# A change to a kernel

A Trainium2 kernel in raw Bass. Each change is traced through the code before it is run; then its result is given, and at the end why.

## The inputs

From the reference program:

~~~python
kernel_name = 'mk_adj_ffn_d1_adj_r2_af7ca8'
~~~

The reference program's inputs, by name, type and shape:

~~~text
x: float32 [16, 512, 128]
adj: int32 [16, 512, 512]
L0_gnn_W: float32 [128, 128]
L0_gnn_a: float32 [1, 256]
L0_ffn_Wr: float32 [128, 8]
L0_ffn_br: float32 [8]
L0_ffn_W1: float32 [8, 128, 256]
L0_ffn_b1: float32 [8, 256]
L0_ffn_W2: float32 [8, 256, 128]
L0_ffn_b2: float32 [8, 128]
L0_ffn_gamma: float32 [128]
L0_ffn_beta: float32 [128]
~~~

## The kernel

This version passes the check below. Parts that the changes do not touch are left out, as marked.

~~~python
from contextlib import ExitStack
import concourse.bass as bass
from concourse import mybir
F32 = mybir.dt.float32
BF16 = mybir.dt.bfloat16
I32 = mybir.dt.int32
U32 = mybir.dt.uint32
ALU = mybir.AluOpType
ACT = mybir.ActivationFunctionType
AX_X = mybir.AxisListType.X
P = 128
MASKED = float(2**53)
ALPHA = 0.2
LN_EPS = 1e-5
CAPACITY_FACTOR = 1.25
TOP_K = 2
KEEP_WARM = 6
def batch_at(half, n):
    h = half + n // 2
    return 2 * h + n % 2, h, n % 2
def gat_moe_kernel(nc, x, adj, gnn_w, gnn_a, w_router, b_router, w1, b1, w2, b2, gamma, beta, out):
    B, N, D = x.shape
    E, _, F = w1.shape
    T = N // P
    FC = F // P
    KC = TOP_K * FC
    WHX = D + 2
    BANK = 512
    assert D == P and N == BANK and T * T == 16 and B % 2 == 0 and B >= 8 and KC == 4
    capacity = float(-(-int(B * N * CAPACITY_FACTOR) // E))
    x_dram = x.rearrange("b (p t) d -> b p t d", t=T)
    out_dram = out.rearrange("b (p t) d -> b p t d", t=T)
    adj_dram = adj.rearrange("b (p t) j -> b p t j", t=T)
    with ExitStack() as ctx:
        def sb(name, shape, dt=F32):
            return ctx.enter_context(nc.sbuf_tensor(name, shape, dt))
        def psum(name, shape, dt=F32):
            return ctx.enter_context(nc.psum_tensor(name, shape, dt))
        def sem(name):
            return ctx.enter_context(nc.semaphore(name))
        x_all = sb("x_all", [P, B, T * D])
        x1b_all = sb("x1b_all", [P, B, T * D])
        x2t_all = sb("x2t_all", [P, B, N])
        x2_sum = sb("x2_sum", [P, B])
        ident = sb("ident", [P, P])
        ones = sb("ones", [P, P])
        minus_half = sb("minus_half", [P, T])
        gnn_w_sb = sb("gnn_w_sb", [P, D])
# ... lines 49 to 51 left out
        wh_weights = sb("wh_weights", [P, D + 1])
        dst_weights = sb("dst_weights", [P, P])
        beta_less_one = sb("beta_less_one", [P, D])
        gamma_bc = sb("gamma_bc", [P, D])
        adj_sb = [sb(f"adj_sb{i}", [P, T, N], I32) for i in range(2)]
        mask = sb("mask", [P, T, N], BF16)
        xn = sb("xn", [P, T, D])
# ... lines 59 to 88 left out
        wr_sb = sb("wr_sb", [P, E])
        br_sb = sb("br_sb", [B, E])
        b1_sb = sb("b1_sb", [E, F])
        b2_sb = sb("b2_sb", [E, D])
        expert_iota = sb("expert_iota", [B, E])
        r_logit = sb("r_logit", [B, E])
        r_scaled = sb("r_scaled", [B, E])
        r_exp = sb("r_exp", [B, E])
        r_weight = sb("r_weight", [B, E])
        r_scale = sb("r_scale", [B, E])
        r_s1 = sb("r_s1", [B, 4])
        r_s2 = sb("r_s2", [B, 4])
        top_val = sb("top_val", [B, 8])
        top_idx = sb("top_idx", [B, 8], U32)
        top_idxf = sb("top_idxf", [B, 8])
        top_w = sb("top_w", [B, 4])
        onehot = sb("onehot", [B, TOP_K, E])
        w_dense = sb("w_dense", [B, E])
        w_diag = sb("w_diag", [B, B, TOP_K])
        idx_diag = sb("idx_diag", [B, B, TOP_K])
        onehot_t = sb("onehot_t", [E, B, TOP_K])
        w_dense_t = sb("w_dense_t", [E, B])
        expert_row = sb("expert_row", [1, B * TOP_K], I32)
        gate_bc = sb("gate_bc", [P, B * TOP_K])
        b1_sel = sb("b1_sel", [P, FC, B * TOP_K])
        b2_mix = adj_sb[0][:].rearrange("p t n -> p (t n)").bitcast(F32).rearrange("p (b d) -> p b d", d=D)
        w1s = [sb(f"w1s{i}", [P, TOP_K, F]) for i in range(2)]
        w2r = [sb(f"w2r{i}", [P, TOP_K, FC, D]) for i in range(2)]
        w2s = [sb(f"w2s{i}", [P, TOP_K, FC, D]) for i in range(2)]
        hidden = [masked_dst, leaky]
        spare = [buf[:].rearrange("p t (u n) -> p (t u) n", u=N // P)[:, q * T:(q + 1) * T, :].rearrange("p t d -> p (t d)")
                 for buf in (logit, prob_t) for q in range(T)]
        x2b, zs, out_sb, zg = spare[0:2], spare[2:4], spare[4:6], spare[6]
        banks = psum("banks", [P, 8, BANK])
        tr_ps = banks[:, 0, :]
        dst_ps = banks[:, 1, :]
        wh_ps = banks[:, 2:4, :].rearrange("p b (u n) -> p (b u) n", u=2)
        lt_ps = [banks[:, 4, :], banks[:, 5, :]]
        av_ps = banks[:, 6:8, :].rearrange("p b (u n) -> p (b u) n", u=2)
        r_ps = banks[:, 0, :]
        r2_ps = banks[:, 1, :]
        b2_ps = banks[:, 4:8, :].rearrange("p b (u d) -> p (b u) d", d=D)
        hid_ps = [banks[:, i, :] for i in range(4)]
        y_ps = [banks[:, 4, :], banks[:, 5, :]]
        s_x = [sem("x_loaded0"), sem("x_loaded1")]
        s_adj = [sem("adj_loaded0"), sem("adj_loaded1")]
        s_gw = sem("gnn_weights_loaded")
        s_rw = sem("router_weights_loaded")
        s_gb = sem("gamma_beta_loaded")
        s_const = sem("pool_constants")
        s_ident = sem("identity_zeroed")
        s_dconst = sem("vector_constants")
        s_prep_ps = sem("gnn_weights_in_psum")
# ... lines 142 to 152 left out
        s_dst = sem("dst_in_psum")
        s_mask = sem("mask_ready")
        s_md = sem("masked_dst_ready")
        s_dch = sem("vector_chain")
# ... lines 157 to 162 left out
        s_inv = sem("inverse_sums_ready")
        s_hatt = sem("h_att_ready")
        s_hexp = sem("h_exp_ready")
        s_x1 = sem("x1_ready")
# ... lines 167 to 171 left out
        s_x2k = [sem("x2_kept0"), sem("x2_kept1")]
        s_rps = sem("router_psum")
        s_rdve = sem("router_vector")
        s_ract = sem("router_scalar")
        s_idx = sem("expert_row_ready")
# ... lines 177 to 179 left out
        s_hid_ps = sem("hidden_in_psum")
# ... lines 181 to 190 left out
        s_store = [sem("out_stored0"), sem("out_stored1")]
        def pipeline(engine, step, first, last, lead, lag):
            lo = first + lead + (first + lead) % 2
            hi = last - lag + 1
            hi -= hi % 2
            for i in range(first, lo):
                step(0, i)
            with engine.Fori(lo // 2, hi // 2) as half:
                step(half, 0)
                step(half, 1)
            for i in range(hi, last + 1):
                step(0, i)
        def in_range(half, n):
            return not isinstance(half, int) or 0 <= 2 * half + n < B
        s_met = {e.engine: sem(f"waits_met_{name}") for name, e in
                 (("sync", nc.sync), ("gpsimd", nc.gpsimd), ("vector", nc.vector))}
        router_steps = {}
        FIRST, LAST = -3, B + 1
        LEAD, LAG = 7, 5
        def waits_met(engine):
            engine.sem_inc(s_met[engine.engine], 1)
        block = ctx.enter_context(nc.Block())
        @block.sync
        def _(sp):
            def load_x(half, n):
                b, h, par = batch_at(half, n)
                if not isinstance(half, int) or b >= 2:
                    sp.wait_ge(s_x[par], 16 * h)
                    waits_met(sp)
                sp.dma_start(x_all[:, b, :].rearrange("p (t d) -> p t d", t=T), x_dram[b]).then_inc(s_x[par], 16)
            def load_adj(half, n):
                b, h, par = batch_at(half, n)
                if not isinstance(half, int) or b >= 2:
                    sp.wait_ge(s_mask, b - 1)
                    waits_met(sp)
                sp.dma_start(adj_sb[par][:], adj_dram[b]).then_inc(s_adj[par], 16)
            load_x(0, 0)
            sp.dma_start(gnn_w_sb[:], gnn_w).then_inc(s_gw, 16)
            sp.dma_start(a_src[:], gnn_a[0:1, 0:D].rearrange("a d -> d a")).then_inc(s_gw, 16)
            sp.dma_start(a_dst[:], gnn_a[0:1, D:2 * D].rearrange("a d -> d a")).then_inc(s_gw, 16)
            load_adj(0, 0)
            load_x(0, 1)
            load_adj(0, 1)
            sp.dma_start(beta_less_one[:], beta.rearrange("(a d) -> a d", a=1).to_broadcast([P, D])).then_inc(s_gb, 16)
            sp.dma_start(gamma_bc[:], gamma.rearrange("(a d) -> a d", a=1).to_broadcast([P, D])).then_inc(s_gb, 16)
            sp.dma_start(wr_sb[:], w_router).then_inc(s_rw, 16)
            sp.dma_start(br_sb[:], b_router.rearrange("(a e) -> a e", a=1).to_broadcast([B, E])).then_inc(s_rw, 16)
            sp.dma_start(b1_sb[:], b1).then_inc(s_rw, 16)
            sp.dma_start(b2_sb[:], b2).then_inc(s_rw, 16)
            load_x(0, 2)
            load_x(0, 3)
            def step(half, n):
                if in_range(half, n + 2) and not (isinstance(half, int) and 2 * half + n + 2 < 2):
                    load_adj(half, n + 2)
                if in_range(half, n + 4) and not (isinstance(half, int) and 2 * half + n + 4 < 4):
                    load_x(half, n + 4)
                if in_range(half, n - 2):
                    b, h, par = batch_at(half, n - 2)
                    sp.wait_ge(s_x2, T * b + T)
                    sp.wait_ge(s_x1, 2 * b + 2)
                    waits_met(sp)
                    sp.dma_start(x_all[:, b, :], x2s[par][:]).then_inc(s_x2k[par], 16)
            pipeline(sp, step, FIRST, LAST, LEAD, LAG)
            def load_experts(half, n):
                b, h, par = batch_at(half, n)
                e0 = sp.value_load(expert_row[0:1, bass.ds(b * TOP_K, 1)], min_val=0, max_val=E - 1)
                e1 = sp.value_load(expert_row[0:1, bass.ds(b * TOP_K + 1, 1)], min_val=0, max_val=E - 1)
                if not isinstance(half, int) or b >= 2:
                    sp.wait_ge(s_hid_ps, KC * (b - 1))
                    waits_met(sp)
                for k, e in enumerate((e0, e1)):
                    sp.dma_start(w1s[par][:, k, :], w1[e]).then_inc(s_w1[par], 16)
                if not isinstance(half, int) or b >= 2:
                    sp.wait_ge(s_w2, TOP_K * (b - 1))
                    waits_met(sp)
                for k, e in enumerate((e0, e1)):
# ... lines 267 to 270 left out
            def step2(half, n):
                if in_range(half, n + 1) and not (isinstance(half, int) and 2 * half + n + 1 < 2):
                    load_experts(half, n + 1)
            pipeline(sp, step2, 0, B - 2, 4, 1)
        @block.gpsimd
        def _(pool):
            count = [0]
            nc.gpsimd.memset(ident[:], 0.0).then_inc(s_ident, 1)
            pool.wait_ge(s_ident, 1)
            nc.gpsimd.affine_select(out=ident[:], in_=ident[:], compare_op=ALU.not_equal, fill=1.0, base=0,
                                    pattern=[[-1, P]], channel_multiplier=1).then_inc(s_const, 1)
            nc.gpsimd.memset(minus_half[:], -0.5).then_inc(s_const, 1)
            nc.gpsimd.iota(expert_iota[:], pattern=[[1, E]], base=0, channel_multiplier=0,
                           allow_small_or_imprecise_dtypes=True).then_inc(s_const, 1)
            pool.wait_ge(s_const, 3)
            def moments(bn, sums, rstd, chain, base, scaled_mean=None):
# ... lines 287 to 289 left out
                pool.wait_ge(chain, base + 2)
                nc.gpsimd.tensor_tensor(sums[:, 3, :], sums[:, 1, :], sums[:, 1, :], ALU.mult).then_inc(chain, 1)
                pool.wait_ge(chain, base + 4)
                waits_met(pool)
                nc.gpsimd.tensor_scalar(sums[:, 2, :], sums[:, 2, :], 1.0 / D, LN_EPS, ALU.mult, ALU.add).then_inc(chain, 1)
                nc.gpsimd.tensor_scalar(sums[:, 3, :], sums[:, 3, :], 0.25, 0.0, ALU.mult, ALU.add).then_inc(chain, 1)
                if scaled_mean is not None:
                    nc.gpsimd.tensor_scalar(scaled_mean, sums[:, 0, :], -0.5, 0.0, ALU.mult, ALU.add).then_inc(chain, 1)
                pool.wait_ge(chain, base + 6)
                nc.gpsimd.tensor_tensor(sums[:, 1, :], sums[:, 2, :], sums[:, 3, :], ALU.add).then_inc(chain, 1)
                pool.wait_ge(chain, base + (8 if scaled_mean is not None else 7))
                nc.gpsimd.tensor_tensor(rstd, sums[:, 1, :], minus_half[:], ALU.pow).then_inc(chain, 1)
            def norm1_scalars(half, n):
# ... lines 303 to 310 left out
                pool.wait_ge(s_pch1, base + 8)
                nc.gpsimd.tensor_tensor(mr1[:], sums1[:, 0, :], rstd1[par][:], ALU.mult).then_inc(s_pch1, 1)
                pool.wait_ge(s_pch1, base + 9)
                waits_met(pool)
                nc.gpsimd.tensor_scalar(nb1[par][:], mr1[:], -0.5, 0.0, ALU.mult, ALU.add).then_inc(s_rstd1, 2)
            def norm2(half, n):
                b, h, par = batch_at(half, n)
                base = 9 * b
                if isinstance(half, int) and b == 0:
                    pool.wait_ge(s_gb, 32)
                    nc.gpsimd.tensor_scalar(beta_less_one[:], beta_less_one[:], -1.0, 1.0, ALU.add,
                                            ALU.mult).then_inc(s_const, 1)
                    pool.wait_ge(s_const, 4)
                if not isinstance(half, int) or b >= 1:
# ... lines 325 to 332 left out
                for t in range(T):
                    tile = slice(t * D, (t + 1) * D)
                    nc.gpsimd.tensor_scalar(x2s[par][:, tile], x1s[par][:, tile], nm2[:, t:t + 1], rstd2[:, t:t + 1],
                                            ALU.add, ALU.mult).then_inc(s_x2, 1)
                nc.gpsimd.tensor_tensor(x1b_all[:, b, :].rearrange("p (t d) -> p t d", t=T),
                                        x1s[par][:].rearrange("p (t d) -> p t d", t=T),
                                        beta_less_one[:].unsqueeze(1).to_broadcast([P, T, D]), ALU.add).then_inc(s_x1b, 1)
            def step(half, n):
                if in_range(half, n - 2):
                    norm2(half, n - 2)
                if in_range(half, n + 3):
                    norm1_scalars(half, n + 3)
            pipeline(pool, step, FIRST, LAST, LEAD, LAG)
            def step2(half, n):
                if in_range(half, n):
                    b, h, par = batch_at(half, n)
                    if isinstance(half, int) and b == 0:
                        for q in range(2):
                            pool.wait_ge(s_x2k[q], 16 * (B // 2))
                        pool.wait_ge(s_b2mix, 1)
                    if not isinstance(half, int) or b >= 2:
                        pool.wait_ge(s_z, b - 1)
                    nc.gpsimd.tensor_tensor(x2b[par].rearrange("p (t d) -> p t d", t=T),
                                            x_all[:, b, :].rearrange("p (t d) -> p t d", t=T),
                                            b2_mix[:, b, :].unsqueeze(1).to_broadcast([P, T, D]), ALU.add).then_inc(s_x2b, 1)
                if in_range(half, n - 1):
                    b, h, par = batch_at(half, n - 1)
                    if not isinstance(half, int) or b >= 1:
                        pool.wait_ge(s_rstd3, b)
                    if not isinstance(half, int) or b >= 2:
                        pool.wait_ge(s_o, T * (b - 1))
                    pool.wait_ge(s_mv3, T * b + T)
                    waits_met(pool)
                    nc.gpsimd.tensor_scalar(veps3[:], mv3[par][:, :, 1], LN_EPS, 1.0, ALU.add, ALU.mult).then_inc(s_pch3, 1)
                    pool.wait_ge(s_pch3, b + 1)
                    nc.gpsimd.tensor_tensor(rstd3[par][:], veps3[:], minus_half[:], ALU.pow).then_inc(s_rstd3, 1)
            pipeline(pool, step2, 0, B, 4, 2)
        @block.vector
        def _(dve):
            nc.vector.memset(ones[:], 1.0).then_inc(s_dconst, 1)
            for i in range(2):
                nc.vector.memset(whx[i][:], 1.0).then_inc(s_dconst, 1)
            def stats1_waits(half, n):
                b, h, par = batch_at(half, n)
                dve.wait_ge(s_x[par], 16 * h + 16)
                if not isinstance(half, int) or b >= 2:
                    dve.wait_ge(s_rstd1, 2 * (b - 1))
            def stats1(half, n):
                b, h, par = batch_at(half, n)
                for t in range(T):
                    nc.vector.bn_stats(bn1[par][:, t, :], x_all[:, b, t * D:(t + 1) * D]).then_inc(s_bn1, 1)
            def mask_waits(half, n):
                b, h, par = batch_at(half, n)
                dve.wait_ge(s_adj[par], 16 * h + 16)
                if not isinstance(half, int) or b >= 1:
                    dve.wait_ge(s_md, T * b)
            def make_mask(half, n):
                b, h, par = batch_at(half, n)
                nc.vector.tensor_scalar(mask[:].rearrange("p t (c k) -> p t c k", c=T),
                                        adj_sb[par][:].rearrange("p t (k c) -> p t c k", c=T),
                                        0.0, -MASKED, ALU.is_le, ALU.mult).then_inc(s_mask, 1)
            def masked_max_waits(half, n):
                b, h, par = batch_at(half, n)
                dve.wait_ge(s_mask, b + 1)
                if not isinstance(half, int) or b >= 1:
                    dve.wait_ge(s_logit, T * b)
                    dve.wait_ge(s_leaky, T * b)
                    dve.wait_ge(s_dch, 4 * b)
                dve.wait_ge(s_dst, b + 1)
            def masked_max(half, n):
                for t in range(T):
                    nc.vector.tensor_tensor_reduce(out=masked_dst[:, t, :], in0=mask[:, t, :], in1=dst_ps, scale=1.0,
                                                   scalar=-3e38, op0=ALU.add, op1=ALU.max,
                                                   accum_out=dst_max[:, t:t + 1]).then_inc(s_md, 1)
            def row_bound(half, n):
                b, h, par = batch_at(half, n)
                dve.wait_ge(s_md, T * b + T)
                nc.vector.tensor_tensor(z_max[:], whx[par][:, :, 0], dst_max[:], ALU.add).then_inc(s_dch, 1)
            def row_maximum(half, n):
                b, h, par = batch_at(half, n)
                dve.wait_ge(s_dch, 4 * b + 1)
                nc.vector.scalar_tensor_tensor(out=row_max[:], in0=z_max[:], scalar=ALPHA, in1=z_max[:],
                                               op0=ALU.mult, op1=ALU.max).then_inc(s_dch, 1)
            def shifts(half, n):
                b, h, par = batch_at(half, n)
                src = whx[par][:, :, 0]
                dve.wait_ge(s_dch, 4 * b + 2)
                nc.vector.tensor_tensor(shift_pos[:], src, row_max[:], ALU.subtract).then_inc(s_dch, 1)
                nc.vector.scalar_tensor_tensor(out=shift_neg[:], in0=src, scalar=ALPHA, in1=row_max[:],
                                               op0=ALU.mult, op1=ALU.subtract).then_inc(s_dch, 1)
            def logits(half, n):
                b, h, par = batch_at(half, n)
                dve.wait_ge(s_dch, 4 * b + 4)
                for t in range(T):
                    dve.wait_ge(s_leaky, T * b + t + 1)
                    if not isinstance(half, int) or b >= 1:
                        dve.wait_ge(s_lt, T * (b - 1) + t + 1)
                    nc.vector.scalar_tensor_tensor(out=logit[:, t, :], in0=masked_dst[:, t, :],
                                                   scalar=shift_pos[:, t:t + 1], in1=leaky[:, t, :],
                                                   op0=ALU.add, op1=ALU.max).then_inc(s_logit, 1)
            def inverse_waits(half, n):
                b, h, par = batch_at(half, n)
                if not isinstance(half, int) or b >= 1:
                    dve.wait_ge(s_hatt, T * b)
                dve.wait_ge(s_av, T * b + T)
            def invert_sums(half, n):
                nc.vector.reciprocal(inv_sum[:], av_ps[:, :, D]).then_inc(s_inv, 1)
            def residual1_part(half, n):
                b, h, par = batch_at(half, n)
                dve.wait_ge(s_hatt, T * b + T)
                nc.vector.scalar_tensor_tensor(out=x1_part[:], in0=h_att[:].rearrange("p t d -> p (t d)"), scalar=0.0,
                                               in1=x_all[:, b, :], op0=ALU.max, op1=ALU.add).then_inc(s_x1, 1)
            def residual1(half, n):
                b, h, par = batch_at(half, n)
                dve.wait_ge(s_hexp, b + 1)
                dve.wait_ge(s_x1, 2 * b + 1)
                if not isinstance(half, int) or b >= 2:
                    dve.wait_ge(s_x1b, b - 1)
                    dve.wait_ge(s_bn2, T * (b - 1))
                nc.vector.scalar_tensor_tensor(out=x1s[par][:], in0=h_exp[:], scalar=1.0, in1=x1_part[:],
                                               op0=ALU.min, op1=ALU.add).then_inc(s_x1, 1)
            def stats2(half, n):
                b, h, par = batch_at(half, n)
                dve.wait_ge(s_x1, 2 * b + 2)
                if not isinstance(half, int) or b >= 2:
                    dve.wait_ge(s_x2, T * (b - 1))
                for t in range(T):
                    nc.vector.bn_stats(bn2[par][:, t, :], x1s[par][:, t * D:(t + 1) * D]).then_inc(s_bn2, 1)
            def step(half, n):
                if in_range(half, n):
                    masked_max(half, n)
                if in_range(half, n + 3):
                    stats1_waits(half, n + 3)
                if in_range(half, n):
                    dve.wait_ge(s_wh, batch_at(half, n)[0] + 1)
                if in_range(half, n + 1):
                    mask_waits(half, n + 1)
                if in_range(half, n):
                    row_bound(half, n)
                    row_maximum(half, n)
                if in_range(half, n + 3):
                    stats1(half, n + 3)
                if in_range(half, n):
                    shifts(half, n)
                if in_range(half, n + 1):
                    make_mask(half, n + 1)
                if in_range(half, n - 1):
                    inverse_waits(half, n - 1)
                    invert_sums(half, n - 1)
                if in_range(half, n):
                    logits(half, n)
                if in_range(half, n - 1):
                    residual1_part(half, n - 1)
                    residual1(half, n - 1)
                    stats2(half, n - 1)
                if in_range(half, n + 1):
                    masked_max_waits(half, n + 1)
                    waits_met(dve)
            pipeline(dve, step, FIRST, LAST, LEAD, LAG)
            rc = [0]
            def link(ins):
                rc[0] += 1
                ins.then_inc(s_rdve, 1)
                dve.wait_ge(s_rdve, rc[0])
            def row_softmax(src, dst, s, n_act):
                link(nc.vector.reduce_max(s[:, 0:1], src, AX_X))
                link(nc.vector.tensor_scalar(s[:, 1:2], s[:, 0:1], -1.0, None, ALU.mult))
                dve.wait_ge(s_ract, n_act)
                link(nc.vector.reduce_sum(s[:, 2:3], r_exp[:], AX_X))
                link(nc.vector.reciprocal(s[:, 3:4], s[:, 2:3]))
                link(nc.vector.tensor_scalar(dst, r_exp[:], s[:, 3:4], None, ALU.mult))
            dve.wait_ge(s_rw, 64)
            dve.wait_ge(s_rps, 1)
            link(nc.vector.scalar_tensor_tensor(out=r_logit[:], in0=r_ps[0:B, 0:E], scalar=1.0 / N, in1=br_sb[:],
                                                op0=ALU.mult, op1=ALU.add))
            row_softmax(r_logit[:], r_weight[:], r_s1, 1)
            dve.wait_ge(s_rps, 2)
            link(nc.vector.tensor_scalar(r_scale[:], r2_ps[0:B, 0:E], float(N), None, ALU.mult))
            link(nc.vector.reciprocal(r_scale[:], r_scale[:]))
            link(nc.vector.tensor_scalar(r_scale[:], r_scale[:], capacity, 1.0, ALU.mult, ALU.min))
            link(nc.vector.tensor_tensor(r_scaled[:], r_weight[:], r_scale[:], ALU.mult))
            row_softmax(r_scaled[:], r_weight[:], r_s2, 2)
            link(nc.vector.max(top_val[:], r_weight[:]))
            link(nc.vector.max_index(top_idx[:], top_val[:], r_weight[:]))
            link(nc.vector.tensor_copy(top_idxf[:], top_idx[:]))
            for k in range(TOP_K):
                link(nc.vector.tensor_scalar(idx_diag[:, :, k], ident[0:B, 0:B], top_idxf[:, k:k + 1], None, ALU.mult))
            router_steps["indexed"] = rc[0]
            link(nc.vector.tensor_tensor(top_w[:, 0:1], top_val[:, 1:2], top_val[:, 0:1], ALU.subtract))
            dve.wait_ge(s_rps, 3)
            nc.vector.tensor_copy(expert_row[:], r2_ps[0:1, 0:B * TOP_K]).then_inc(s_idx, 1)
            dve.wait_ge(s_ract, 3)
            link(nc.vector.tensor_scalar(top_w[:, 0:1], top_w[:, 1:2], 1.0, None, ALU.add))
            link(nc.vector.reciprocal(top_w[:, 2:3], top_w[:, 0:1]))
            link(nc.vector.tensor_tensor(top_w[:, 3:4], top_w[:, 2:3], top_w[:, 1:2], ALU.mult))
            for k in range(TOP_K):
                link(nc.vector.tensor_scalar(onehot[:, k, :], expert_iota[:], top_idxf[:, k:k + 1], None, ALU.is_equal))
                link(nc.vector.tensor_scalar(w_diag[:, :, k], ident[0:B, 0:B], top_w[:, 2 + k:3 + k], None, ALU.mult))
            link(nc.vector.tensor_scalar(w_dense[:], onehot[:, 0, :], top_w[:, 2:3], None, ALU.mult))
            link(nc.vector.scalar_tensor_tensor(out=w_dense[:], in0=onehot[:, 1, :], scalar=top_w[:, 3:4],
                                                in1=w_dense[:], op0=ALU.mult, op1=ALU.add))
            router_ready = rc[0]
            dve.wait_ge(s_rps, 4)
            for k in range(TOP_K):
                link(nc.vector.tensor_copy(onehot_t[:, :, k], r_ps[0:E, 16 * k:16 * k + B]))
            link(nc.vector.tensor_copy(w_dense_t[:], r_ps[0:E, 32:32 + B]))
            link(nc.vector.tensor_copy(gate_bc[:], r_ps[:, 64:64 + B * TOP_K]))
            transposed = rc[0]
            dve.wait_ge(s_rps, 5)
            link(nc.vector.tensor_copy(b1_sel[:], r2_ps[:, 64:64 + FC * B * TOP_K].rearrange("p (c n) -> p c n", c=FC)))
            router_steps["ready"], router_steps["transposed"], router_steps["selected"] = router_ready, transposed, rc[0]
            dve.wait_ge(s_rps, 6)
            nc.vector.tensor_copy(b2_mix[:], b2_ps).then_inc(s_b2mix, 1)
            def scale_w2(half, n):
                b, h, par = batch_at(half, n)
                dve.wait_ge(s_w2r[par], 32 * h + 32)
                if not isinstance(half, int) or b >= 2:
                    dve.wait_ge(s_y, b - 1)
                for k in range(TOP_K):
                    nc.vector.tensor_scalar(w2s[par][:, k], w2r[par][:, k], gate_bc[:, bass.ds(b * TOP_K + k, 1)], None,
                                            ALU.mult).then_inc(s_w2, 1)
            def stats3(half, n):
                b, h, par = batch_at(half, n)
                dve.wait_ge(s_y, b + 1)
                dve.wait_ge(s_x2b, b + 1)
                if not isinstance(half, int) or b >= 2:
                    dve.wait_ge(s_zg, T * (b - 1))
                nc.vector.tensor_tensor(zs[par], y_ps[par], x2b[par], ALU.add).then_inc(s_z, 1)
                dve.wait_ge(s_z, b + 1)
                if not isinstance(half, int) or b >= 1:
                    dve.wait_ge(s_mv3, T * b)
                if not isinstance(half, int) or b >= 2:
                    dve.wait_ge(s_rstd3, b - 1)
                for t in range(T):
                    nc.vector.bn_stats(bn3[:, t, :], zs[par][:, t * D:(t + 1) * D]).then_inc(s_bn3, 1)
                dve.wait_ge(s_bn3, T * b + T)
                waits_met(dve)
                for t in range(T):
                    nc.vector.bn_aggr(mv3[par][:, t, :], bn3[:, t, :]).then_inc(s_mv3, 1)
            def finish(half, n):
# ... lines 573 to 576 left out
                for t in range(T):
                    tile = slice(t * D, (t + 1) * D)
                    nc.vector.scalar_tensor_tensor(out=zg[:, tile], in0=zs[par][:, tile], scalar=mv3[par][:, t, 0:1],
                                                   in1=gamma_bc[:], op0=ALU.subtract, op1=ALU.mult).then_inc(s_zg, 1)
                dve.wait_ge(s_rstd3, b + 1)
                if not isinstance(half, int) or b >= 2:
                    dve.wait_ge(s_store[par], 16 * h)
                for t in range(T):
                    tile = slice(t * D, (t + 1) * D)
                    dve.wait_ge(s_zg, T * b + t + 1)
                    nc.vector.scalar_tensor_tensor(out=out_sb[par][:, tile], in0=zg[:, tile],
                                                   scalar=rstd3[par][:, t:t + 1],
                                                   in1=x1b_all[:, b, t * D:(t + 1) * D], op0=ALU.mult,
                                                   op1=ALU.add).then_inc(s_o, 1)
            dve.wait_ge(s_gb, 32)
            dve.wait_ge(s_x1b, B)
            def step2(half, n):
                if in_range(half, n + 1):
                    scale_w2(half, n + 1)
                if in_range(half, n - 1):
                    finish(half, n - 1)
                if in_range(half, n):
                    stats3(half, n)
# ... lines 600 to 602 left out
        def _(act):
            act.wait_ge(s_gw, 48)
            nc.scalar.copy(a_dst_wide[:], a_dst[:, 0:1].to_broadcast([P, P])).then_inc(s_prep, 1)
            act.wait_ge(s_prep_ps, 1)
            nc.scalar.copy(wh_weights[:, 0:D + 1], tr_ps[:, 0:D + 1]).then_inc(s_prep, 1)
            nc.scalar.copy(dst_weights[:], dst_ps[:, 0:P]).then_inc(s_prep, 1)
            def norm1(half, n):
                b, h, par = batch_at(half, n)
                act.wait_ge(s_rstd1, 2 * b + 2)
                if not isinstance(half, int) or b >= 1:
                    act.wait_ge(s_xt_ps, b)
                for t in range(T):
                    nc.scalar.activation(xn[:, t, :], x_all[:, b, t * D:(t + 1) * D], ACT.Identity,
                                         bias=nb1[par][:, t:t + 1], scale=rstd1[par][:, t:t + 1]).then_inc(s_xn, 1)
            def copy_xnt(half, n):
                b, h, par = batch_at(half, n)
                act.wait_ge(s_xt_ps, b + 1)
                if not isinstance(half, int) or b >= 1:
                    act.wait_ge(s_dst, b)
                nc.scalar.copy(xnt[:], tr_ps).then_inc(s_xt, 1)
            def copy_wh(half, n):
                b, h, par = batch_at(half, n)
                act.wait_ge(s_wh_ps, b + 1)
                if isinstance(half, int) and b < 2:
                    act.wait_ge(s_dconst, 3)
                if not isinstance(half, int) or b >= 2:
                    act.wait_ge(s_av, T * (b - 1))
                    act.wait_ge(s_dch, 4 * (b - 1))
                nc.scalar.copy(whx[par][:, :, 0:D + 1], wh_ps[:, :, 0:D + 1]).then_inc(s_wh, 1)
            def leaky_part(half, n, tiles):
                b, h, par = batch_at(half, n)
                if 0 in tiles:
                    act.wait_ge(s_dch, 4 * b + 4)
                    if not isinstance(half, int) or b >= 1:
                        act.wait_ge(s_logit, T * b)
                for t in tiles:
                    nc.scalar.activation(leaky[:, t, :], masked_dst[:, t, :], ACT.Identity,
                                         bias=shift_neg[:, t:t + 1], scale=ALPHA).then_inc(s_leaky, 1)
            def normalize(half, n):
                b, h, par = batch_at(half, n)
                act.wait_ge(s_inv, b + 1)
                if not isinstance(half, int) or b >= 1:
                    act.wait_ge(s_hexp, b)
                    act.wait_ge(s_x1, 2 * b)
                for t in range(T):
                    nc.scalar.activation(h_att[:, t, :], av_ps[:, t, 0:D], ACT.Copy,
                                         scale=inv_sum[:, t:t + 1]).then_inc(s_hatt, 1)
            def exp_h(half, n):
                b, h, par = batch_at(half, n)
                act.wait_ge(s_hatt, T * b + T)
                if not isinstance(half, int) or b >= 1:
                    act.wait_ge(s_x1, 2 * b)
                nc.scalar.activation(h_exp[:], h_att[:].rearrange("p t d -> p (t d)"), ACT.Exp).then_inc(s_hexp, 1)
            def probs(half, n, tiles):
                b, h, par = batch_at(half, n)
                for t in tiles:
                    act.wait_ge(s_lt, T * b + t + 1)
                    if not isinstance(half, int) or b >= 1:
                        act.wait_ge(s_av, T * (b - 1) + t + 1)
                    nc.scalar.activation(prob_t[:, t, :], lt_ps[t % 2], ACT.Exp).then_inc(s_prob, 1)
            def copy_x2t(half, n):
                b, h, par = batch_at(half, n)
                act.wait_ge(s_x2t_ps, b + 1)
                nc.scalar.activation(x2t_all[:, b, :], tr_ps, ACT.Copy,
                                     accum_out=x2_sum[:, bass.ds(b, 1)]).then_inc(s_x2t, 1)
            def step(half, n):
                if in_range(half, n):
                    leaky_part(half, n, range(0, 2))
                if in_range(half, n + 1):
                    copy_xnt(half, n + 1)
                if in_range(half, n):
                    leaky_part(half, n, range(2, T))
                if in_range(half, n - 1):
                    normalize(half, n - 1)
                if in_range(half, n):
                    probs(half, n, range(0, 1))
                if in_range(half, n - 1):
                    exp_h(half, n - 1)
                if in_range(half, n):
                    probs(half, n, range(1, 2))
                if in_range(half, n + 1):
                    copy_wh(half, n + 1)
                if in_range(half, n + 2):
                    norm1(half, n + 2)
                if in_range(half, n):
                    probs(half, n, range(2, T))
                if in_range(half, n - 2):
                    copy_x2t(half, n - 2)
            pipeline(act, step, FIRST, LAST, LEAD, LAG)
            act.wait_ge(s_rdve, 3)
            nc.scalar.activation(r_exp[:], r_logit[:], ACT.Exp, bias=r_s1[:, 1:2]).then_inc(s_ract, 1)
            act.wait_ge(s_rdve, 12)
            nc.scalar.activation(r_exp[:], r_scaled[:], ACT.Exp, bias=r_s2[:, 1:2]).then_inc(s_ract, 1)
            act.wait_ge(s_rdve, router_steps["indexed"] + 1)
            nc.scalar.activation(top_w[:, 1:2], top_w[:, 0:1], ACT.Exp).then_inc(s_ract, 1)
            act.wait_ge(s_ract, 3)
            nc.scalar.activation(r_exp[:], r_logit[:], ACT.Gelu).then_inc(s_ract, 1)
            act.wait_ge(s_rdve, router_steps["selected"])
            def step2(half, n):
                if in_range(half, n):
                    b, h, par = batch_at(half, n)
                    if not isinstance(half, int) or b >= 2:
                        act.wait_ge(s_y, b - 1)
                    for kc in range(KC):
                        k, c = kc // FC, kc % FC
                        act.wait_ge(s_hid_ps, KC * b + kc + 1)
                        nc.scalar.activation(hidden[par][:, kc, :], hid_ps[kc], ACT.Gelu,
                                             bias=b1_sel[:, c, bass.ds(b * TOP_K + k, 1)]).then_inc(s_hid, 1)
                if in_range(half, n - 2):
                    b, h, par = batch_at(half, n - 2)
                    act.wait_ge(s_o, T * b + T)
                    act.dma_start(out_dram[b], out_sb[par].rearrange("p (t d) -> p t d", t=T)).then_inc(s_store[par], 16)
            pipeline(act, step2, 0, B + 1, 4, 2)
            for par in range(2):
                act.wait_ge(s_store[par], 16 * (B // 2))
        @block.tensor
        def _(pe):
            pe.wait_ge(s_const, 1)
            pe.wait_ge(s_gw, 48)
            pe.wait_ge(s_prep, 1)
            nc.tensor.transpose(tr_ps[:, 1:D + 1], gnn_w_sb[:], ident[:])
            nc.tensor.matmul(tr_ps[:, 0:1], gnn_w_sb[:], a_src[:], start=True, stop=True)
            nc.tensor.matmul(dst_ps[:, 0:P], gnn_w_sb[:], a_dst_wide[:], start=True, stop=True).then_inc(s_prep_ps, 1)
            pe.wait_ge(s_prep, 3)
            def transpose_xn(half, n):
                b, h, par = batch_at(half, n)
                if in_range(half, n - 4):
                    pe.wait_ge(s_x2t, b - 3)
                if not isinstance(half, int) or b >= 1:
                    pe.wait_ge(s_xt, b)
                for t in range(T):
                    pe.wait_ge(s_xn, T * b + t + 1)
                    last = nc.tensor.transpose(tr_ps[:, t * P:(t + 1) * P], xn[:, t, :], ident[:])
                last.then_inc(s_xt_ps, 1)
            def project(half, n):
                b, h, par = batch_at(half, n)
                if not isinstance(half, int) or b >= 1:
                    pe.wait_ge(s_wh, b)
                for _ in range(KEEP_WARM):
                    nc.tensor.matmul(wh_ps[:, T - 1, 0:P], ident[:], dst_weights[:], start=True, stop=True)
                pe.wait_ge(s_xt, b + 1)
                for t in range(T):
                    last = nc.tensor.matmul(wh_ps[:, t, 0:D + 1], xnt[:, t * P:(t + 1) * P], wh_weights[:],
                                            start=True, stop=True)
                last.then_inc(s_wh_ps, 1)
                if not isinstance(half, int) or b >= 1:
                    pe.wait_ge(s_md, T * b)
                nc.tensor.matmul(dst_ps, dst_weights[:], xnt[:], start=True, stop=True).then_inc(s_dst, 1)
            def transpose_x2(half, n):
                b, h, par = batch_at(half, n)
                pe.wait_ge(s_x2, T * b + T)
                if in_range(half, n + 3):
                    pe.wait_ge(s_xt, b + 4)
                elif isinstance(half, int):
                    pe.wait_ge(s_xt, B)
                if not isinstance(half, int) or b >= 1:
                    pe.wait_ge(s_x2t, b)
                for t in range(T):
                    last = nc.tensor.transpose(tr_ps[:, t * P:(t + 1) * P], x2s[par][:, t * D:(t + 1) * D], ident[:])
                last.then_inc(s_x2t_ps, 1)
            def transpose_logits(half, n, t):
                b, h, par = batch_at(half, n)
                pe.wait_ge(s_logit, T * b + t + 1)
                if not isinstance(half, int) or T * b + t >= 2:
                    pe.wait_ge(s_prob, T * b + t - 1)
                for c in range(T):
                    last = nc.tensor.transpose(lt_ps[t % 2][:, c * P:(c + 1) * P], logit[:, t, c * P:(c + 1) * P],
                                               ident[:])
                last.then_inc(s_lt, 1)
            def attend(half, n, t):
                b, h, par = batch_at(half, n)
                pe.wait_ge(s_prob, T * b + t + 1)
                if t == 0:
                    pe.wait_ge(s_wh, b + 1)
                    if not isinstance(half, int) or b >= 1:
                        pe.wait_ge(s_hatt, T * b)
                for c in range(T):
                    last = nc.tensor.matmul(av_ps[:, t, 0:D + 1], prob_t[:, t, c * P:(c + 1) * P],
                                            whx[par][:, c, 1:WHX], start=(c == 0), stop=(c == T - 1))
                last.then_inc(s_av, 1)
            def step(half, n):
                if in_range(half, n + 1):
                    project(half, n + 1)
                if in_range(half, n):
                    transpose_logits(half, n, 0)
                    transpose_logits(half, n, 1)
                if in_range(half, n - 2):
                    transpose_x2(half, n - 2)
                if in_range(half, n):
                    for t in range(T):
                        if t + 2 < T:
                            transpose_logits(half, n, t + 2)
                        attend(half, n, t)
                if in_range(half, n + 2):
                    transpose_xn(half, n + 2)
            pipeline(pe, step, FIRST, LAST, LEAD, LAG)
            pe.wait_ge(s_x2t, B)
            pe.wait_ge(s_rw, 64)
            nc.tensor.matmul(r_ps[0:B, 0:E], x2_sum[:], wr_sb[:], start=True, stop=True).then_inc(s_rps, 1)
            pe.wait_ge(s_rdve, 6)
            nc.tensor.matmul(r2_ps[0:B, 0:E], ones[0:B, 0:B], r_weight[:], start=True, stop=True).then_inc(s_rps, 1)
            pe.wait_ge(s_rdve, router_steps["indexed"])
            nc.tensor.matmul(r2_ps[0:1, 0:B * TOP_K], ones[0:B, 0:1], idx_diag[:].rearrange("b c k -> b (c k)"),
                             start=True, stop=True).then_inc(s_rps, 1)
            pe.wait_ge(s_rdve, router_steps["ready"])
            for k in range(TOP_K):
                nc.tensor.transpose(r_ps[0:E, 16 * k:16 * k + B], onehot[:, k, :], ident[0:B, 0:B])
            nc.tensor.transpose(r_ps[0:E, 32:32 + B], w_dense[:], ident[0:B, 0:B])
            nc.tensor.matmul(r_ps[:, 64:64 + B * TOP_K], ones[0:B, :], w_diag[:].rearrange("b c k -> b (c k)"),
                             start=True, stop=True).then_inc(s_rps, 1)
            pe.wait_ge(s_rdve, router_steps["transposed"])
            oh = onehot_t[:].rearrange("e b k -> e (b k)")
            for c in range(FC):
                last = nc.tensor.matmul(r2_ps[:, 64 + c * B * TOP_K:64 + (c + 1) * B * TOP_K],
                                        b1_sb[:, c * P:(c + 1) * P], oh, start=True, stop=True)
            last.then_inc(s_rps, 1)
            pe.wait_ge(s_rdve, router_steps["selected"])
            def hidden_part(half, n):
                b, h, par = batch_at(half, n)
                pe.wait_ge(s_w1[par], 32 * h + 32)
                for kc in range(KC):
                    k, c = kc // FC, kc % FC
                    if not isinstance(half, int) or b >= 1:
                        pe.wait_ge(s_hid, KC * (b - 1) + kc + 1)
                    nc.tensor.matmul(hid_ps[kc], w1s[par][:, k, c * P:(c + 1) * P], x2t_all[:, b, :],
                                     start=True, stop=True).then_inc(s_hid_ps, 1)
            def out_part(half, n):
                b, h, par = batch_at(half, n)
                pe.wait_ge(s_hid, KC * b + KC)
                pe.wait_ge(s_w2, TOP_K * b + TOP_K)
                if isinstance(half, int) and b == 0:
                    pe.wait_ge(s_b2mix, 1)
                if not isinstance(half, int) or b >= 2:
                    pe.wait_ge(s_z, b - 1)
                for t in range(T):
                    for kc in range(KC):
                        last = nc.tensor.matmul(y_ps[par][:, t * D:(t + 1) * D], hidden[par][:, kc, t * P:(t + 1) * P],
                                                w2s[par][:, kc // FC, kc % FC, :], start=(kc == 0), stop=(kc == KC - 1))
                last.then_inc(s_y, 1)
            hidden_part(0, 0)
            pe.wait_ge(s_hatt, T * B)
            for b in range(B):
                last = nc.tensor.matmul(b2_ps[:, b, :], w_dense_t[:, b:b + 1].to_broadcast([E, P]), b2_sb[:],
                                        start=True, stop=True)
            last.then_inc(s_rps, 1)
            def step2(half, n):
                if in_range(half, n + 1):
                    hidden_part(half, n + 1)
                if in_range(half, n):
                    out_part(half, n)
            pipeline(pe, step2, 0, B - 1, 4, 2)
_INS = ['x', 'adj', 'L0_gnn_W', 'L0_gnn_a', 'L0_ffn_Wr', 'L0_ffn_br', 'L0_ffn_W1', 'L0_ffn_b1', 'L0_ffn_W2', 'L0_ffn_b2',
        'L0_ffn_gamma', 'L0_ffn_beta']
_OUTS = [((16, 512, 128), 'float32')]
def kernel(**inputs):
    import numpy as _np
    import concourse.bacc as _bacc
    from concourse import mybir as _mybir
    from concourse.bass_utils import run_bass_kernel_spmd as _run
    nc = _bacc.Bacc("TRN2", target_bir_lowering=False, num_devices=1)
    arrays, args = {}, []
    for name in _INS:
        a = _np.ascontiguousarray(inputs[name])
        arrays[f"in_{name}_dram"] = a
        args.append(nc.dram_tensor(f"in_{name}_dram", a.shape, _mybir.dt.from_np(a.dtype), kind="ExternalInput").ap())
    for i, (shape, dtype) in enumerate(_OUTS):
        dt = _mybir.dt.from_np(_np.dtype(dtype))
        args.append(nc.dram_tensor(f"out_{i}_dram", shape, dt, kind="ExternalOutput").ap())
    gat_moe_kernel(nc, *args)
# ... lines 872 to 874 left out
~~~

## The check

Each version is built for the chip and then run in the instruction-level simulator with its race detector on. The run must end, and the outputs must be finite and agree with the reference within bounds. A version can fail by a data race, a semaphore race, a deadlock, NaN or inf, wrong values, a read of memory that it has not written, or a refusal by the build. The simulator fills memory that was never written with NaN and refuses most reads of bytes that still belong to an earlier tile.

## Change 1, to the kernel above

~~~diff
--- before.py
+++ after.py
@@ -14,7 +14,6 @@
 LN_EPS = 1e-5
 CAPACITY_FACTOR = 1.25
 TOP_K = 2
-KEEP_WARM = 6
 def batch_at(half, n):
     h = half + n // 2
     return 2 * h + n % 2, h, n % 2
@@ -112,6 +111,7 @@
         gate_bc = sb("gate_bc", [P, B * TOP_K])
         b1_sel = sb("b1_sel", [P, FC, B * TOP_K])
         b2_mix = adj_sb[0][:].rearrange("p t n -> p (t n)").bitcast(F32).rearrange("p (b d) -> p b d", d=D)
+        b2_diag = adj_sb[1][:].rearrange("p t n -> p (t n)").bitcast(F32).rearrange("p (b d) -> p b d", d=D)[0:B]
         w1s = [sb(f"w1s{i}", [P, TOP_K, F]) for i in range(2)]
         w2r = [sb(f"w2r{i}", [P, TOP_K, FC, D]) for i in range(2)]
         w2s = [sb(f"w2s{i}", [P, TOP_K, FC, D]) for i in range(2)]
@@ -228,8 +228,9 @@
             sp.dma_start(gnn_w_sb[:], gnn_w).then_inc(s_gw, 16)
             sp.dma_start(a_src[:], gnn_a[0:1, 0:D].rearrange("a d -> d a")).then_inc(s_gw, 16)
             sp.dma_start(a_dst[:], gnn_a[0:1, D:2 * D].rearrange("a d -> d a")).then_inc(s_gw, 16)
+            load_x(0, 1)
             load_adj(0, 0)
-            load_x(0, 1)
+            load_x(0, 2)
             load_adj(0, 1)
             sp.dma_start(beta_less_one[:], beta.rearrange("(a d) -> a d", a=1).to_broadcast([P, D])).then_inc(s_gb, 16)
             sp.dma_start(gamma_bc[:], gamma.rearrange("(a d) -> a d", a=1).to_broadcast([P, D])).then_inc(s_gb, 16)
@@ -237,7 +238,6 @@
             sp.dma_start(br_sb[:], b_router.rearrange("(a e) -> a e", a=1).to_broadcast([B, E])).then_inc(s_rw, 16)
             sp.dma_start(b1_sb[:], b1).then_inc(s_rw, 16)
             sp.dma_start(b2_sb[:], b2).then_inc(s_rw, 16)
-            load_x(0, 2)
             load_x(0, 3)
             def step(half, n):
                 if in_range(half, n + 2) and not (isinstance(half, int) and 2 * half + n + 2 < 2):
@@ -541,6 +541,11 @@
             dve.wait_ge(s_rps, 5)
             link(nc.vector.tensor_copy(b1_sel[:], r2_ps[:, 64:64 + FC * B * TOP_K].rearrange("p (c n) -> p c n", c=FC)))
             router_steps["ready"], router_steps["transposed"], router_steps["selected"] = router_ready, transposed, rc[0]
+            dve.wait_ge(s_mask, B)
+            dve.wait_ge(s_adj[1], 16 * (B // 2))
+            link(nc.vector.tensor_tensor(b2_diag, b2_ps[0:B, B - 1, :].unsqueeze(1).to_broadcast([B, B, D]),
+                                         ident[0:B, 0:B].unsqueeze(2).to_broadcast([B, B, D]), ALU.mult))
+            router_steps["spread"] = rc[0]
             dve.wait_ge(s_rps, 6)
             nc.vector.tensor_copy(b2_mix[:], b2_ps).then_inc(s_b2mix, 1)
             def scale_w2(half, n):
@@ -674,12 +679,10 @@
                     leaky_part(half, n, range(2, T))
                 if in_range(half, n - 1):
                     normalize(half, n - 1)
-                if in_range(half, n):
-                    probs(half, n, range(0, 1))
                 if in_range(half, n - 1):
                     exp_h(half, n - 1)
                 if in_range(half, n):
-                    probs(half, n, range(1, 2))
+                    probs(half, n, range(0, 2))
                 if in_range(half, n + 1):
                     copy_wh(half, n + 1)
                 if in_range(half, n + 2):
@@ -738,8 +741,6 @@
                 b, h, par = batch_at(half, n)
                 if not isinstance(half, int) or b >= 1:
                     pe.wait_ge(s_wh, b)
-                for _ in range(KEEP_WARM):
-                    nc.tensor.matmul(wh_ps[:, T - 1, 0:P], ident[:], dst_weights[:], start=True, stop=True)
                 pe.wait_ge(s_xt, b + 1)
                 for t in range(T):
                     last = nc.tensor.matmul(wh_ps[:, t, 0:D + 1], xnt[:, t * P:(t + 1) * P], wh_weights[:],
@@ -813,9 +814,10 @@
             pe.wait_ge(s_rdve, router_steps["transposed"])
             oh = onehot_t[:].rearrange("e b k -> e (b k)")
             for c in range(FC):
-                last = nc.tensor.matmul(r2_ps[:, 64 + c * B * TOP_K:64 + (c + 1) * B * TOP_K],
+                nc.tensor.matmul(r2_ps[:, 64 + c * B * TOP_K:64 + (c + 1) * B * TOP_K],
                                         b1_sb[:, c * P:(c + 1) * P], oh, start=True, stop=True)
-            last.then_inc(s_rps, 1)
+            pe.wait_ge(s_hatt, T * B)
+            nc.tensor.matmul(b2_ps[0:B, B - 1, :], w_dense_t[:], b2_sb[:], start=True, stop=True).then_inc(s_rps, 1)
             pe.wait_ge(s_rdve, router_steps["selected"])
             def hidden_part(half, n):
                 b, h, par = batch_at(half, n)
@@ -840,9 +842,10 @@
                                                 w2s[par][:, kc // FC, kc % FC, :], start=(kc == 0), stop=(kc == KC - 1))
                 last.then_inc(s_y, 1)
             hidden_part(0, 0)
-            pe.wait_ge(s_hatt, T * B)
-            for b in range(B):
-                last = nc.tensor.matmul(b2_ps[:, b, :], w_dense_t[:, b:b + 1].to_broadcast([E, P]), b2_sb[:],
+            pe.wait_ge(s_rdve, router_steps["spread"])
+            for q in range(B // T):
+                last = nc.tensor.matmul(b2_ps[:, q * T:(q + 1) * T, :].rearrange("p b d -> p (b d)"), ones[0:B, :],
+                                        b2_diag[:, q * T:(q + 1) * T, :].rearrange("p b d -> p (b d)"),
                                         start=True, stop=True)
             last.then_inc(s_rps, 1)
             def step2(half, n):
~~~

### Trace

1. Hunks in order.
 - `KEEP_WARM` goes.
 - `b2_diag`, a new F32 view of `adj_sb[1]`, partitions 0 to B-1.
 - SP order becomes x0, weights, x1, adj0, x2, adj1, touching `s_x`, `s_adj`.
 - A later hunk drops the old `load_x(0, 2)` before `load_x(0, 3)`.
 - DVE: two waits and one linked `tensor_tensor` from `b2_ps[0:B, B-1, :]` (bank 7) into `b2_diag`; new key `"spread"`.
 - ACT: `probs` for tiles 0 and 1 now both follow `exp_h`.
 - PE `project`: the warming matmuls into `wh_ps[:, T-1, 0:P]` go.
 - PE router: the fifth `s_rps` increment moves to a new matmul into bank 7.
 - PE: sixteen broadcast matmuls become four of `ones` by `b2_diag` into banks 4 to 7.

2. Sizes. The output shape gives B=16, N=512, D=128, so T=4. `KC == 4` with `TOP_K = 2` gives FC=2, F=256. `adj_sb[1]` holds 4*512=2048 four-byte elements per partition, so `(b d)` with d=128 gives 16 by 128, and `[0:B]` keeps 16 partitions: `b2_diag` is [16, 16, 128]. No memory is added.

3. `KEEP_WARM`: the constant and its printed loop leave together. Does a wait leave too? `pe.wait_ge(s_wh, b)` stays above `pe.wait_ge(s_xt, b + 1)`. Slot T-1 of `wh_ps` is still written by the `for t in range(T)` projections before `copy_wh` reads it. Nothing read the warming results, as the projection into the slot used `start=True`.

4. SP order. `load_x(0, 2)` has b=2, h=1, par=0, so it executes `sp.wait_ge(s_x[0], 16)`. That is met by the x0 DMA, issued first. `load_x(0, 3)` waits for `s_x[1]` at 16, met by x1, issued before adj0. Neither wait depends on an engine, so SP cannot stick. Can two loads share one semaphore in flight? x2 starts only after x0's full 16, so `s_x[0]`'s value 16 belongs to x0 alone; the same holds for x1 and x3. The Trainium skill's DMA page says that only the full count means the data has landed, and the waits use full counts. `step` skips indices under 4, so x2 and x3 are not loaded twice; x4 waits for `s_x[0]` at 32.

5. adj1 is now issued after x0 has landed. `load_adj(0, 1)` itself waits for nothing, and the `s_gb` and `s_rw` loads merely start later. DVE's `mask_waits` for b=1 needs `s_adj[1]` at 16, which still comes.

6. ACT order. At step n=5: leaky 5, xnt 6, normalize 4, `exp_h` 4, probs 5 tiles 0 and 1, `copy_wh` 6, and so on. Could `exp_h(4)` need something that probs 5 tile 0 releases? It waits for `s_hatt` 20, given by `normalize(4)` ahead of it on ACT, and for `s_x1` 8. `normalize(4)` waits for that same 8 already, so no new requirement precedes probs. `s_x1` 8 comes from `residual1(3)`, in DVE's previous step, whose `s_hexp` 4 came from ACT's step 4. No cycle. For n=0 there is no n-1 work, and at n=B there are no probs.

7. Does probs tile 0 then tile 1 lock with PE? PE issues `transpose_logits` 0 and 1 before either needs a current-batch `s_prob`: at t=1 it needs `T*b + 0`, the previous batch's total. Tile 2 needs `T*b+1`, met by tile 0. `attend(0)` needs `T*b+1` and `s_hatt` at T*b, the latter from `normalize` ahead of probs. The sequence advances.

8. New bank 7 matmul. `pe.wait_ge(s_rdve, router_steps["transposed"])` precedes it, and `transposed` is taken after the links that write `onehot_t`, `w_dense_t` and `gate_bc`. `b2_sb` was covered by `pe.wait_ge(s_rw, 64)`. Shapes: `w_dense_t` [E, 16] and `b2_sb` [E, 128] give [16, 128], matching `b2_ps[0:B, 15, :]`, columns 384 to 511 of bank 7. Is anyone still in bank 7? It was `av_ps`. `pe.wait_ge(s_hatt, T * B)` means 64 normalizes finished; each batch's normalizes waited for `s_inv`, so DVE's reciprocal reads finished too. Closed by that wait.

9. Fifth increment. DVE's `dve.wait_ge(s_rps, 5)` then reads `r2_ps`, written by the two b1 matmuls, which no longer carry an increment. Does the bank 7 matmul's completion cover them? The skill's TensorE page states that matmuls start and complete in program order. So an increment on the later one covers both. The counts remain 1 router, 2 sums, 3 index, 4 transposes, 5 here, 6 the last group. The bank 7 matmul does not touch bank 1 while DVE copies `b1_sel`.

10. New DVE operand. in0 [16,128] becomes [16,1,128] and spreads to [16,16,128]; in1 `ident[0:B, 0:B]` becomes [16,16,1] and spreads likewise; out is [16,16,128]. One input is in PSUM, the other in SBUF, and both start at partition 0; the PSUM page allows one PSUM tensor input. The output is fp32 in SBUF. `ident` was set by Pool before PE's `s_const` wait, and DVE already waited on PE results. Bank 7 data: `s_rps` 5 covers the matmul that wrote it.

11. Does the write into `adj_sb[1]` meet an adjacency load or reader? Odd batches 1 to 15 make eight loads, so `dve.wait_ge(s_adj[1], 128)` means all landed. `s_mask` at 16 means every mask read is done. Both counts arise in the main pipeline, before this point in DVE's program, so neither wait can hang. No printed later line writes `adj_sb[1]`; `b2_mix` uses `adj_sb[0]`.

12. Arithmetic. `b2_diag[p, b, d]` is mix[p, d] where p equals b, and zero elsewhere, so every element is written. The four matmuls use `ones[0:B, :]` [16,128] with moving [16,512]; the output at any partition and (b, d) is the sum over p, which is mix[b, d]. The removed form gave the same sum over E for each b, broadcast over 128 partitions. Zeros times finite values add nothing.

13. Four final matmuls: q=0 covers b 0 to 3, columns 0 to 511 of bank 4; q=3 covers bank 7. Each output is exactly one bank of 512 fp32. The merge `p b d -> p (b d)` is contiguous on both sides. `start=True` for each, one group per bank. WAR on bank 7: DVE's reading link increments `s_rdve`, and PE waits for `"spread"`. Banks 4 and 5 were `lt_ps`: attend consumed the probs before `s_hatt` reached 64, so ACT's reads are over. The dropped second `s_hatt` wait is covered by the earlier one on PE.

14. Possible deadlock: `hidden_part(0, 0)` now stands before the spread wait and waits for `s_w1[0]` 32 from SP. SP needs `expert_row`, produced long before spread (lines 267 to 270 are left out, but lie inside the unchanged loader). DVE's spread link needs only `s_rps` 5 and finished counts. Then PE gives `s_rps` 6, DVE gives `s_b2mix`, and Pool and `out_part` proceed. hid_ps uses banks 0 to 3, disjoint from bank 7, after `"selected"`.

15. `"spread"` is rc after one more link. `"selected"` was stored before it, so ACT's and PE's thresholds do not move, and the vector body precedes the tensor body in the file, so the key exists. `link` also makes DVE wait for its own count.

16. No fault stands. The riskiest new access is the overwrite of `adj_sb[1]` and its read by PE; `dve.wait_ge(s_adj[1], 16 * (B // 2))` with `dve.wait_ge(s_mask, B)` closes the first, and `pe.wait_ge(s_rdve, router_steps["spread"])` the second. The forecast is a pass.

Verdict before the run: it passes the check (chance of passing: 90 in 100).

### Result

The version passed the check.

## Why change 1 passed

A near version failed with a data race:

~~~text
PsumBankConflict: PSUM bank conflict (core 0): DVE READ(banks) and the earlier PE WRITE(banks) both use PSUM bank 1, partitions 0-31, and nothing orders them: the earlier instruction is PE instruction #735 and engine DVE is only synchronized with PE instructions through #733.
Prior Instruction I-4043 :  PE Matmult out=[dt.float32@banks_set+512:[[4096, 128], [1, 512]]] in=[dt.float32@x2t_all_set:[[8192, 128], [1, 512]], dt.float32@w1s0_set+128:[[512, 128], [1, 128]]] start_tensor_calc=True stop_tensor_calc=True tile_size=(128, 128) tile_position=(0, 0)  update:S[hidden_in_psum]++1
[cut]
~~~

From that version to this one:

~~~diff
--- before.py
+++ after.py
@@ -229,6 +229,7 @@
             sp.dma_start(a_src[:], gnn_a[0:1, 0:D].rearrange("a d -> d a")).then_inc(s_gw, 16)
             sp.dma_start(a_dst[:], gnn_a[0:1, D:2 * D].rearrange("a d -> d a")).then_inc(s_gw, 16)
+            load_x(0, 1)
             load_adj(0, 0)
-            load_x(0, 1)
+            load_x(0, 2)
             load_adj(0, 1)
             sp.dma_start(beta_less_one[:], beta.rearrange("(a d) -> a d", a=1).to_broadcast([P, D])).then_inc(s_gb, 16)
@@ -238,5 +239,4 @@
             sp.dma_start(b1_sb[:], b1).then_inc(s_rw, 16)
             sp.dma_start(b2_sb[:], b2).then_inc(s_rw, 16)
-            load_x(0, 2)
             load_x(0, 3)
             def step(half, n):
@@ -544,5 +544,5 @@
             dve.wait_ge(s_mask, B)
             dve.wait_ge(s_adj[1], 16 * (B // 2))
-            link(nc.vector.tensor_tensor(b2_diag, r2_ps[0:B, 128:128 + D].unsqueeze(1).to_broadcast([B, B, D]),
+            link(nc.vector.tensor_tensor(b2_diag, b2_ps[0:B, B - 1, :].unsqueeze(1).to_broadcast([B, B, D]),
                                          ident[0:B, 0:B].unsqueeze(2).to_broadcast([B, B, D]), ALU.mult))
             router_steps["spread"] = rc[0]
@@ -817,5 +817,6 @@
                 nc.tensor.matmul(r2_ps[:, 64 + c * B * TOP_K:64 + (c + 1) * B * TOP_K],
                                         b1_sb[:, c * P:(c + 1) * P], oh, start=True, stop=True)
-            nc.tensor.matmul(r2_ps[0:B, 128:128 + D], w_dense_t[:], b2_sb[:], start=True, stop=True).then_inc(s_rps, 1)
+            pe.wait_ge(s_hatt, T * B)
+            nc.tensor.matmul(b2_ps[0:B, B - 1, :], w_dense_t[:], b2_sb[:], start=True, stop=True).then_inc(s_rps, 1)
             pe.wait_ge(s_rdve, router_steps["selected"])
             def hidden_part(half, n):
@@ -842,5 +843,4 @@
                 last.then_inc(s_y, 1)
             hidden_part(0, 0)
-            pe.wait_ge(s_hatt, T * B)
             pe.wait_ge(s_rdve, router_steps["spread"])
             for q in range(B // T):
~~~

The easiest place to break is the DVE read that fills `b2_diag`. PE's next work is `hidden_part(0, 0)`, and PE enters it after `pe.wait_ge(s_rdve, router_steps["selected"])`. That count is stored before the spread link, so nothing holds PE back until the read ends.

The near version read `r2_ps[0:B, 128:128 + D]`, which is bank 1. `hid_ps[1]` is also bank 1. The message names that pair of engines and bank: a DVE READ and a PE Matmult of `x2t_all` and `w1s0` that updates `hidden_in_psum`, at partitions 0-31. DVE was ordered with PE only through #733, while the writer was #735. The count fits the matmul that gives the fifth `s_rps`, then kc=0 and kc=1 (likely). Disjoint columns would not help: the Trainium skill's PSUM page states the rule by bank and quadrant, and the message applies it.

Here the operand is `b2_ps[0:B, B - 1, :]`, bank 7, and `hid_ps` covers banks 0 to 3. PE writes bank 7 again only after `pe.wait_ge(s_rdve, router_steps["spread"])`. Bank 7 held `av_ps`, so `pe.wait_ge(s_hatt, T * B)` now precedes the new matmul; a version without that earlier wait is not run. `b1_sel`'s read of bank 1 stays covered by `"selected"`.

On a chip. No chip run of this version is shown, and a pass in the simulator leaves that open.

The trace in hindsight. Step 14 decided it: "hid_ps uses banks 0 to 3, disjoint from bank 7", with step 13's `"spread"` wait guarding the later writes and step 8's `s_hatt` wait the first one. Recounted: `s_hatt` reaches 64, `s_adj[1]` reaches 128, and b=15 occupies columns 384 to 511 of bank 7. The pass settles for the simulator the doubts about the new load order, the `probs` order and the reuse of `adj_sb[1]`. Step 14 relied in part on the loader's left-out lines 267 to 270, and said so.

To carry over. When a new read of a PSUM bank is added behind a semaphore count that already releases another engine, list the banks and quadrants which that engine reads or writes before a wait that covers the new read, and check that none is the one being read, whatever the columns.
